# A change to a kernel

A Trainium2 kernel in raw Bass. Each change is traced through the code before it is run; then its result is given, and at the end why.

## The inputs

From the reference program:

~~~python
kernel_name = 'mk_flamingo_gated_d1_seqx_r4_c88f54'
~~~

The reference program's inputs, by name, type and shape:

~~~text
x: float32 [32, 112, 256]
ctx_1024: float32 [32, 375, 256]
g_xattn: float32 [1]
g_ffn: float32 [1]
L0_xattn_Wq: float32 [256, 256]
L0_xattn_bq: float32 [256]
L0_xattn_Wk: float32 [256, 256]
L0_xattn_bk: float32 [256]
L0_xattn_Wv: float32 [256, 256]
L0_xattn_bv: float32 [256]
L0_xattn_Wo: float32 [256, 256]
L0_xattn_bo: float32 [256]
L0_xattn_w1: float32 [64, 3]
L0_xattn_b1: float32 [64]
L0_xattn_w2: float32 [64, 64]
L0_xattn_b2: float32 [64]
L0_xattn_w3: float32 [1, 64]
L0_xattn_b3: float32 [1]
L0_ffn_w_gate: float32 [1024, 256]
L0_ffn_w_up: float32 [1024, 256]
L0_ffn_w_down: float32 [256, 1024]
~~~

## The kernel

This version passes the check below. Parts that the changes do not touch are left out, as marked.

~~~python
import math
from contextlib import ExitStack
import concourse.bass as bass
from concourse import mybir
F32 = mybir.dt.float32
BF16 = mybir.dt.bfloat16
ALU = mybir.AluOpType
ACT = mybir.ActivationFunctionType
AX = mybir.AxisListType
B, SQ, SK, D = 32, 112, 375, 256
H, DK = 16, 16
P = 128
C = D // P
HG = P // DK
KC = 3
KR = P
KEYS = [min(KR, SK - c * KR) for c in range(KC)]
SKP = KC * KR
VW = 32
F = 1024
FC = F // P
DH = 64
LOG_T_MIN, LOG_T_MAX = math.log(0.1), math.log(10.0)
EPS = 1e-5
ROUND = 1.5 * 2.0 ** 23
FLT_MAX = 3.4028234663852886e38
PARTS = 3
K_STACK = [0, 1, 2, 0, 1, 0]
STACK = len(K_STACK) * DK
MROW = STACK
SLOTS = 8
RING = 4
KRING = 6
CRING = 6
VRING = 3
SRING = 8
K_AHEAD = 2
Q_AHEAD = 2
V_LAG = 2
BACK = 26
O_LAG = 4
P_LAG = 5
LN_GROUPS = [(0, 1), (1, 4), (4, 10)]
HOMED = 4
LN2 = math.log(2.0)
TILES = B * SQ // P
GROUP = 2
EARLY_TILES = 22
EARLY_GROUPS = EARLY_TILES // GROUP
HRING, XRING = 3, 6
XSC_MIN = 1e-5 * math.sqrt(EPS)
GROUPS = TILES // GROUP
TAIL = SLOTS * B + 2
def gated_block(nc, x_d, ctx_d, cst, out_d):
    qbounce = nc.dram_tensor("qbounce", (KRING, PARTS, DK * H, SQ), BF16).ap()
    x2_d = nc.dram_tensor("x2_dram", (B, SQ, D), F32).ap()
# ... lines 57 to 59 left out
    with es:
        def sb(name, shape, dt=F32):
            return es.enter_context(nc.sbuf_tensor(name, shape, dt))
        def ps(name, shape, dt=F32):
            return es.enter_context(nc.psum_tensor(name, shape, dt))
        def sem(name):
            return es.enter_context(nc.semaphore(name))
        wq, wk, wv, wo = (sb(f"w{n}_sb", [P, C, D]) for n in "qkvo")
        bq, bk = sb("bq_sb", [P, C]), sb("bk_sb", [P, C])
# ... lines 69 to 72 left out
        gx, tg, ln2 = sb("gx_sb", [P, 1]), sb("tg_sb", [P, 1]), sb("ln2_sb", [P, 1])
        ident, identb = sb("ident_sb", [P, P]), sb("identb_sb", [P, P], BF16)
        hmask = sb("hmask_sb", [P, HG])
        st1, mv = sb("st1", [SQ, B, 6]), sb("mv", [SQ, B, 2])
        rstd, vpe, sdev = sb("rstd", [SQ, B]), sb("vpe", [P, B]), sb("sdev", [P, B])
        ctxt = sb("ctxt", [P, CRING, C, SK])
        xn, xnt = sb("xn", [SQ, D]), sb("xnt", [P, C, SQ])
        kp, qp = sb("kp", [P, 2, C, PARTS, SK], BF16), sb("qp", [P, 2, PARTS, C, SQ], BF16)
        kf, qf = sb("kf", [P, C, SK]), sb("qf", [P, C, SQ])
        room = sb("kst", [P, KRING * H * SKP // 2])
        stacks = room.ap().bitcast(BF16).rearrange("p (i h k) -> p i h k", i=KRING, h=H)
        kst = [stacks[0:MROW + PARTS, i] for i in range(KRING)]
# ... lines 85 to 99 left out
        rl, on, onn, ong = sb("rl", [SQ, H]), sb("on", [SQ, D]), sb("onn", [SQ, D]), sb("ong", [SQ, D])
# ... lines 101 to 103 left out
        LN_REST = LN_GROUPS[-1][1]
        PAIRS = (B - LN_REST) // 2
        x_in_pt = pt[0:SQ, :, :, :].rearrange("s a c q -> s (a c q)")
        passing = [x2[:, :, :], xt[0:SQ, :, :], xm[:, :, :]]
        def x_row(b):
            return x_in_pt[:, b * D:(b + 1) * D]
        FW = D * F // P
        gf, tgf, tgd = sb("gf_sb", [P, 1]), sb("tgf", [P, 1]), sb("tgd", [P, 1])
# ... lines 112 to 127 left out
        def roomy(ring, elements, bf16=False):
            first = room_at[0]
            each = elements // 2 if bf16 else elements
            room_at[0] = first + ring * each
            view = room.ap().bitcast(BF16) if bf16 else room.ap()
            scale = 2 if bf16 else 1
            return [view[:, scale * (first + i * each):scale * (first + (i + 1) * each)] for i in range(ring)]
# ... lines 135 to 137 left out
        def need(k):
            return (P * k + P - 1) // SQ
        def xqt(k):
            slot = k % EARLY_TILES
            home, at = (in_kp, slot) if slot < 17 else (in_kf, slot - 17)
            return home[:, at * D:(at + 1) * D].rearrange("p (c r) -> p c r", c=C)
        p_s = [ps(f"p_s{i}", [P, 2, 512]) for i in range(2)]
        p_t = [ps(f"p_t{i}", [P, 512]) for i in range(2)]
        p_o = ps("p_o", [P, 512])
        p_m = ps("p_m", [P, 512])
        RIDE, RIDE_H, RIDE_G = SK, H // 4 * SQ, H // 4 * SQ + 2 * H
# ... lines 149 to 154 left out
        OT_AT, XT_AT = 2, 0
        V_AT = {6: (0, V_LAG), 7: (1, V_LAG), 0: (2, V_LAG + 1)}
        V_COPY_AT = {7: (0, V_LAG), 0: (1, V_LAG + 1), 1: (2, V_LAG + 1)}
# ... lines 158 to 161 left out
        def st_home(r, i):
            return p_s[1][:, i, :] if r + BACK >= TAIL and r % 2 == 1 else p_t[i][:, :]
        def ride_of(t, m5):
            return last_ride if m5 == B - 1 else ride[t % 2]
        def p_xq(i):
            home = p_s[0].ap().bitcast(BF16).rearrange("p b k -> p (b k)") if i < EARLY_GROUPS else p_t[1].ap().bitcast(BF16)
            return home[:, 0:GROUP * D].rearrange("p (g c r) -> p g c r", g=GROUP, c=C)
        s_wk, s_wq, s_w = sem("s_k_weights"), sem("s_q_weights"), sem("s_weights")
        s_bk, s_k = sem("s_k_bias"), sem("s_ident")
# ... lines 171 to 173 left out
        s_kd = sem("s_k0_split_chain")
# ... lines 175 to 177 left out
        s_ctx = [sem(f"s_ctx{i}") for i in range(CRING)]
        s_pre, s_ln, s_lnq = sem("s_setup_dve"), sem("s_ln_dve"), sem("s_ln_sqrt")
        s_prp, s_pra = sem("s_setup_pool"), sem("s_setup_act")
        s_xn, s_xt, s_xtc = sem("s_xn"), sem("s_xt"), sem("s_xt_copied")
        s_kmm, s_kc, s_kx, s_kp2 = (sem(f"s_k_{i}") for i in ("projected", "copied", "split_chain", "split"))
        s_qmm, s_qc, s_qs, s_qx, s_qp2 = (sem(f"s_q_{i}") for i in ("projected", "copied", "summed", "split_chain", "split"))
        s_vmm, s_vc = sem("s_v_projected"), sem("s_v_copied")
        s_kst = [sem(f"s_kstack{i}") for i in range(KRING)]
# ... lines 186 to 195 left out
        s_gfl, s_abs, s_tot, s_tn, s_scl, s_wqx, s_fw = (sem(f"s_f_{i}") for i in (
            "gate_loaded", "abs_sums", "total", "totals_chain", "scaled", "levels_chain", "levels"))
# ... lines 198 to 206 left out
        WEIGHTS = 11
        PRP_ONES, PRP_ROWS, PRP_LN2, PRP_VA = 1, 3, 4, 4 + VRING
        WQ, IDB, TGBO, W1B = 2, 3, 4, 7
        WRAW_AT, ABS_AT, TOT_AT, VA_AT = (5, -4, 1), (11, 5, 8), 12, 17
        SCALE_AT, LEVELS_AT, SCALED = (16, 13, 14), (19, 14, 16), (3, 1, 2)
        PAIR_AT, PAIR_BN, PAIR_AGGR, ROWS_AT = 2, 6, 7, 9
        TN_TOT, TN_SCALE, TN_TGD = 2, 3, 4
        LN_DONE = 4 * len(LN_GROUPS)
        LN_VPE, LN_ALL = LN_DONE + 1, LN_DONE + 2
        LN_AT, LN_SQRT_AT, LN_RSTD_AT = (None, -15, -7), (None, -15, -7), (None, -15, -7)
        REST_VAR, REST_SQRT, REST_RSTD = PAIR_AT + 3 * PAIRS + 3, PAIR_AT + 3 * PAIRS + 4, PAIR_AT + 3 * PAIRS + 6
        def ln_group(x):
            return next(i for i, (first, end) in enumerate(LN_GROUPS) if first <= x < end)
        def pair_at(t, lag):
            j, off = divmod(t - PAIR_AT - lag, 3)
            return j if off == 0 and 0 <= j < PAIRS else None
        def count(per_batch, n, extra=0):
            return per_batch * n + extra
        def ring_count(per_use, n, ring):
            return per_use * (n // ring + 1)
        ORDER = ["V2", "Q", "K0", "OP", "K1", "OB", "V0", "V1"]
        OF = {"Q": Q_AHEAD, "V0": -V_LAG, "V1": -V_LAG, "V2": -V_LAG - 1, "OP": -P_LAG, "K0": K_AHEAD, "K1": K_AHEAD, "OB": -O_LAG}
        def active(piece, n):
            return 0 <= n + OF[piece] < B
        def emptied(piece, n):
            b = n + OF[piece]
            return {
                "Q": (s_qc, count(1, b, 1)),
                "V0": (s_vc, count(3, b, 1)), "V1": (s_vc, count(3, b, 2)), "V2": (s_vc, count(3, b, 3)),
                "K0": (s_kc, count(2, b, 1)), "K1": (s_kc, count(2, b, 2)),
                "OB": (s_on, count(1, b, 1)), "OP": (s_x2, count(1, b, 1)),
            }[piece]
        def before(piece, n):
            at = ORDER.index(piece)
            while n >= -K_AHEAD:
                at -= 1
                if at < 0:
                    n, at = n - 1, SLOTS - 1
                if n >= -K_AHEAD and active(ORDER[at], n):
                    return emptied(ORDER[at], n)
            return None
        def pair_of(n):
            return n % 2 == 0 and 2 <= n <= B
        BETWEEN = {SLOTS * (B + 3) + 4: 0, SLOTS * (B + 3) + 7: 1, SLOTS * (B + 4) + 2: 2, SLOTS * (B + 4) + 3: 3, SLOTS * (B + 4) + 7: 4, SLOTS * (B + 5) + 6: 5}
        X_AT, SQ_AT = TAIL, 7
        VAR_AT, SQRT_AT, RSTD_AT, RSTD_LATE = SLOTS * B + 6, SLOTS * B + 7, SLOTS * (B + 3) + 2, 18
        LATE_AT = {8: EARLY_GROUPS, 11: EARLY_GROUPS + 1, 14: EARLY_GROUPS + 2}
        def group_at(t, lag):
            i, odd = divmod(t - X_AT - lag, 2)
            return i if odd == 0 and 0 <= i < EARLY_GROUPS else None
        def timeline(slot, tile):
            for t in range(-SLOTS * K_AHEAD, SLOTS * (B + P_LAG + 1) + 7):
                slot(t)
                if t in BETWEEN:
                    tile(BETWEEN[t])
            for s in range(len(BETWEEN), TILES + 6):
                tile(s)
        block = es.enter_context(nc.Block())
        @block.sync
        def _(sp):
            def load_ctx(b):
                sp.dma_start(ctxt[:, b % CRING], ctx_d[b].rearrange("(c p) k -> p c k", p=P)).then_inc(s_ctx[b % CRING], 16)
            def load_xa(b):
                sp.dma_start(xa[:, b % 2, :], x_d[b]).then_inc(s_xa[b % 2], 16)
            def load_w(dst, name, done):
                sp.dma_start(dst[:, :, :], cst[name].rearrange("(c p) o -> p c o", p=P)).then_inc(done, 16)
            def load_x(i):
                first, end = LN_GROUPS[i]
                sp.dma_start(x_in_pt[:, first * D:end * D].rearrange("s (b d) -> s b d", d=D), x_d[first:end].rearrange("b s d -> s b d")).then_inc(s_xs[i], 16)
# ... lines 276 to 281 left out
            load_ctx(2)
            def load_pair(j):
                if j >= len(passing):
                    sp.wait_ge(s_pbn, count(1, j - len(passing), 1))
                b = LN_REST + 2 * j
                sp.dma_start(passing[j % len(passing)], x_d[b:b + 2].rearrange("b s d -> s b d")).then_inc(s_xp[j % len(passing)], 16)
            def stack_k(f, c):
                sp.wait_ge(s_kp2, count(2, f, c + 1))
                for i, part in enumerate(K_STACK):
                    dst = kst[f % KRING][i * DK:(i + 1) * DK].rearrange("d (h c) k -> d h c k", c=C)[:, :, c, 0:SK]
                    sp.dma_start(dst, kp[:, f % 2, c, part, :]).then_inc(s_kst[f % KRING], 16)
            def bounce_q(f):
                sp.wait_ge(s_qp2, count(1, f, 1))
                sp.dma_start(qbounce[f % KRING].rearrange("r (p c) q -> p r (c q)", c=C),
                             qp[:, f % 2].rearrange("p r c q -> p r (c q)")).then_inc(s_qd, 16)
            def load_group(i):
                if i >= 2:
                    sp.wait_ge(s_gx, count(4, i - 2, 1))
                for g in range(GROUP):
                    k = GROUP * i + g
                    sp.dma_start(xl[:, i % 2, g, :], x2_rows[P * k:P * (k + 1)]).then_inc(s_gl[i % 2], 16)
            def slot(t):
# ... lines 304 to 307 left out
                        sp.wait_ge(s_vmm, count(3, n + 3 - CRING, 3))
                    load_ctx(n + 3)
                if p == 3 and 0 <= n - 1 < B:
                    b = n - 1
                    sp.wait_ge(s_mtc, count(1, b, 1))
                    sp.dma_start(qst[b % KRING][MROW:MROW + PARTS], nmt[:, :]).then_inc(s_mrow, 16)
                if p == 4 and 0 <= f < B:
                    bounce_q(f)
                if p == 5 and HOMED <= n + 4 < B:
                    sp.wait_ge(s_xn, count(1, n + 4 - 2, 1))
                    load_xa(n + 4)
                if p == 5 and 0 <= n - 4 < B:
                    m = n - 4
# ... lines 321 to 323 left out
                        sp.wait_ge(s_pbn, PAIRS - 2)
                    sp.dma_start(xm[:, m % 2, :], x_d[m]).then_inc(s_xm[m % 2], 16)
                if p == 5 and 0 <= n - P_LAG < B:
                    m5 = n - P_LAG
                    sp.wait_ge(s_x2, count(1, m5, 1))
                    sp.dma_start(x2_d[m5], x2[:, m5 % 2, :]).then_inc(s_x2d[m5 % 2], 16)
                if p == 6 and 0 <= f < B:
                    if f >= KRING:
                        sp.wait_ge(s_st, count(2 * SLOTS, f - KRING, 2 * SLOTS))
                    stack_k(f, 0)
                if p == 0 and 0 <= n + 1 < B:
                    stack_k(n + 1, 1)
                if p == 7 and 0 <= f < B:
                    sp.wait_ge(s_qd, count(16, f, 16))
                    for row, first in ((0, 0), (3, 1), (5, 2)):
                        src = qbounce[f % KRING][first:PARTS].rearrange("r (d h) q -> (r d) (h q)", d=DK)
                        dst = qst[f % KRING][row * DK:(row + PARTS - first) * DK].rearrange("p h q -> p (h q)")
                        sp.dma_start(dst, src).then_inc(s_qst[f % KRING], 16)
                for i, name in enumerate(("wgt", "wut", "wdt")):
                    if t == WRAW_AT[i]:
                        if i == 0:
                            sp.wait_ge(s_xn, HOMED)
                            sp.wait_ge(s_ln, LN_DONE - 3)
                        sp.dma_start(wraw[i], cst[name].rearrange("(c p) o -> p c o", p=P)).then_inc(s_wl[i], 16)
                j = pair_at(t, 0)
                if j is not None:
                    load_pair(j)
                if 1 <= t - ROWS_AT + 1 < KRING:
                    if t == ROWS_AT:
                        sp.wait_ge(s_prp, PRP_ROWS)
                    sp.dma_start(kst[t - ROWS_AT + 1][MROW:MROW + PARTS], kst[0][MROW:MROW + PARTS]).then_inc(s_ones, 16)
                b = n - P_LAG - 1
                if p == 6 and 0 <= b < B:
# ... lines 357 to 386 left out
        @block.gpsimd
        def _(pool):
            nc.gpsimd.memset(ones, 1.0).then_inc(s_prp, 1)
            pool.wait_ge(s_prp, PRP_ONES)
            nc.gpsimd.memset(stacks[0:MROW + PARTS, :, :, SK:SKP].rearrange("p i h k -> p (i h) k"), 0.0).then_inc(s_prp, 1)
            pool.wait_ge(s_prp, PRP_ONES + 1)
            nc.gpsimd.memset(kst[0][MROW:MROW + PARTS, :, 0:SK], 1.0).then_inc(s_prp, 1)
            pool.wait_ge(s_prp, PRP_ROWS)
            nc.gpsimd.memset(ln2[:, :], LN2).then_inc(s_prp, 1)
            pool.wait_ge(s_prp, PRP_LN2)
            def split_k(b, c):
                pool.wait_ge(s_kc, count(2, b, c + 1))
                if b >= 2:
                    pool.wait_ge(s_kst[(b - 2) % KRING], ring_count(192, b - 2, KRING))
                hi, mid, lo = (kp[:, b % 2, c, i] for i in range(PARTS))
                done = count(6, b, 3 * c) if b == 0 else count(6, b, 3 * c - 3)
                nc.gpsimd.tensor_scalar(hi, kf[:, c], 1.0, 0.0, ALU.mult, ALU.add).then_inc(s_kx, 1)
                pool.wait_ge(s_kx, done + 1)
                nc.gpsimd.tensor_tensor(kf[:, c], kf[:, c], hi, ALU.subtract).then_inc(s_kx, 1)
                pool.wait_ge(s_kx, done + 2)
                nc.gpsimd.tensor_scalar(mid, kf[:, c], 1.0, 0.0, ALU.mult, ALU.add).then_inc(s_kx, 1)
                pool.wait_ge(s_kx, done + 3)
                nc.gpsimd.tensor_tensor(lo, kf[:, c], mid, ALU.subtract).then_inc(s_kp2, 1)
            def split_q(b):
                pool.wait_ge(s_qc, count(1, b, 1))
# ... lines 412 to 417 left out
                pool.wait_ge(s_qs, count(1, b, 1))
                nc.gpsimd.tensor_tensor(qf[:, :, :], qf[:, :, :], hi, ALU.subtract).then_inc(s_qx, 1)
                pool.wait_ge(s_qx, done + 2)
                nc.gpsimd.tensor_scalar(mid, qf[:, :, :], 1.0, 0.0, ALU.mult, ALU.add).then_inc(s_qx, 1)
# ... lines 422 to 424 left out
            def slot(t):
# ... lines 426 to 457 left out
                if p == 2 and pair_of(n):
# ... lines 459 to 461 left out
                    def upto(i):
                        pool.wait_ge(s_fx, 9 * (j - 1) + i)
# ... lines 464 to 468 left out
                    nc.gpsimd.tensor_scalar(fe[:, :], me, even / odd, 0.0, ALU.mult, ALU.add).then_inc(s_fx, 1)
                    nc.gpsimd.tensor_tensor(fb[:, :], me, mo, ALU.subtract).then_inc(s_fx, 1)
                    upto(1)
                    nc.gpsimd.tensor_tensor(fa[:, :], fe[:, :], mo, ALU.add).then_inc(s_fx, 1)
                    upto(3)
                    nc.gpsimd.tensor_scalar(fe[:, :], fb[:, :], even * odd / SK, 0.0, ALU.mult, ALU.add).then_inc(s_fx, 1)
                    nc.gpsimd.tensor_tensor(fc[:, :], ve, vo, ALU.add).then_inc(s_fx, 1)
                    nc.gpsimd.tensor_tensor(prod[:, :, :], sumq[:, t0:t0 + 2, :], sumk[:, t0:t0 + 2, :], ALU.mult).then_inc(s_fx, 1)
# ... lines 477 to 484 left out
                    j = n // 2
                    pool.wait_ge(s_fr, j)
                    nc.gpsimd.tensor_tensor(fd[:, :], fa[:, :], fa[:, :], ALU.mult).then_inc(s_feat, 1)
                    pool.wait_ge(s_feat, 2 * j - 1)
                    pool.wait_ge(s_fx, 9 * j)
                    nc.gpsimd.tensor_tensor(fd[:, :], fd[:, :], fc[:, :], ALU.mult).then_inc(s_feat, 1)
                if p == 5 and 0 < n + 3 < B:
                    x = n + 3
                    pool.wait_ge(s_ln, LN_ALL if x >= LN_REST else 4 * ln_group(x) + 4)
                    pool.wait_ge(s_xt, count(1, x))
                    if x >= HOMED:
                        pool.wait_ge(s_xa[x % 2], ring_count(16, x - HOMED, 2))
                    nc.gpsimd.tensor_scalar(xn[:, :], xa[:, x % 2, :] if x >= HOMED else x_row(x), mv[:, x, 0:1], rstd[:, x:x + 1], ALU.subtract, ALU.mult).then_inc(s_xn, 1)
                if p == 4 and 0 <= n + K_AHEAD < B:
                    split_k(n + K_AHEAD, 0)
# ... lines 500 to 534 left out
        def _(dve):
            steps = [0]
            def chain(ins, done, at):
                steps[0] += 1
                ins.then_inc(done, 1)
                dve.wait_ge(done, at)
            def ln_stats(i):
                first, end = LN_GROUPS[i]
                dve.wait_ge(s_xs[i], 16)
                for b in range(first, end):
                    last = nc.vector.bn_stats(st1[:, b], x_row(b))
                chain(last, s_ln, count(4, i, 1))
                for b in range(first, end):
                    last = nc.vector.bn_aggr(mv[:, b], st1[:, b])
                chain(last, s_ln, count(4, i, 2))
                chain(nc.vector.tensor_scalar(vpe[0:SQ, first:end], mv[:, first:end, 1], EPS, None, ALU.add), s_ln, count(4, i, 3))
            def ln_rstd(i):
                first, end = LN_GROUPS[i]
                dve.wait_ge(s_lnq, i + 1)
                chain(nc.vector.reciprocal(rstd[:, first:end], sdev[0:SQ, first:end]), s_ln, count(4, i, 4))
# ... lines 555 to 559 left out
            chain(nc.vector.tensor_scalar(bq[:, :], bq[:, :], 0.25, None, ALU.mult), s_pre, WQ)
            def split_first_q():
                lo, mid, hi = (qp[:, 0, i] for i in range(PARTS))
                chain(nc.vector.tensor_copy(hi, qf[:, :, :]), s_qx, 1)
                dve.wait_ge(s_qs, 1)
                chain(nc.vector.tensor_tensor(qf[:, :, :], qf[:, :, :], hi, ALU.subtract), s_qx, 2)
                chain(nc.vector.tensor_copy(mid, qf[:, :, :]), s_qx, 3)
                nc.vector.tensor_tensor(lo, qf[:, :, :], mid, ALU.subtract).then_inc(s_qp2, 1)
            def split_first_k():
                hi, mid, lo = (kp[:, 0, 1, i] for i in range(PARTS))
                dve.wait_ge(s_kc, 2)
                chain(nc.vector.tensor_copy(hi, kf[:, 1]), s_kd, 1)
                chain(nc.vector.tensor_tensor(kf[:, 1], kf[:, 1], hi, ALU.subtract), s_kd, 2)
                chain(nc.vector.tensor_copy(mid, kf[:, 1]), s_kd, 3)
                dve.wait_ge(s_kp2, 1)
                nc.vector.tensor_tensor(lo, kf[:, 1], mid, ALU.subtract).then_inc(s_kp2, 1)
            def setup(t):
                for i in range(1, len(LN_GROUPS)):
                    if t == LN_AT[i]:
                        ln_stats(i)
                    if t == LN_RSTD_AT[i]:
                        ln_rstd(i)
                if t == -11:
                    split_first_k()
                if t == -6:
                    dve.wait_ge(s_k, 16)
                    chain(nc.vector.tensor_copy(identb[:, :], ident[:, :]), s_pre, IDB)
                if t == 13:
                    dve.wait_ge(s_w, 16 * WEIGHTS)
# ... lines 589 to 593 left out
                if j is not None:
                    b = LN_REST + 2 * j
                    dve.wait_ge(s_xp[j % len(passing)], ring_count(16, j, len(passing)))
                    for i in range(2):
                        last = nc.vector.bn_stats(st1[:, b + i], passing[j % len(passing)][:, i, :])
# ... lines 599 to 612 left out
            def slot(t):
                n, p = divmod(t, SLOTS)
                m, m5 = n - O_LAG, n - P_LAG
                def copy_v(b, ch):
                    if ch == 0 and b == 0:
                        dve.wait_ge(s_prp, PRP_VA)
                    if ch == 0 and b >= VRING:
                        dve.wait_ge(s_pv, count(4, b - VRING, 4))
                    dve.wait_ge(s_vmm, count(3, b, ch + 1))
                    nc.vector.tensor_tensor(va[b % VRING][0:KEYS[ch], ch, :, 0:DK], p_m[0:KEYS[ch], 0:D].rearrange("k (h d) -> k h d", d=DK),
                                            bv[0:KEYS[ch], :].rearrange("k (h d) -> k h d", d=DK), ALU.add).then_inc(s_vc, 1)
                i = group_at(t, 4)
                if i is not None:
# ... lines 626 to 630 left out
                if p == 2 and 0 <= n + Q_AHEAD < B:
                    b = n + Q_AHEAD
                    dve.wait_ge(s_qmm, count(1, b, 1))
                    if b > 0:
                        dve.wait_ge(s_qp2, count(1, b))
                    nc.vector.tensor_tensor(qf[:, :, :], p_m[:, 0:C * SQ].rearrange("p (c q) -> p c q", c=C),
                                            bq[:, :].unsqueeze(2).to_broadcast([P, C, SQ]), ALU.add).then_inc(s_qc, 1)
                    dve.wait_ge(s_qc, count(1, b, 1))
                    nc.vector.tensor_reduce(sumq[:, b % SRING, :], qf[:, :, :], axis=AX.X, op=ALU.add).then_inc(s_qs, 1)
                    if b == 0:
                        split_first_q()
                if p == 4 and 0 <= m5 < B:
                    dve.wait_ge(s_op, count(1, m5, 1))
                    dve.wait_ge(s_xb, count(1, m5, 1))
                    if m5 >= 2:
                        dve.wait_ge(s_x2d[m5 % 2], ring_count(16, m5 - 2, 2))
                    nc.vector.scalar_tensor_tensor(out=x2[:, m5 % 2, :], in0=p_m[0:SQ, 0:D], scalar=tg[0:SQ, 0:1], in1=xm[:, m5 % 2, :],
                                                   op0=ALU.mult, op1=ALU.add).then_inc(s_x2, 1)
                if p == 6 and 0 <= m < B:
                    ob = p_m[0:SQ, 0:H * VW].rearrange("q (h v) -> q h v", v=VW)
                    dve.wait_ge(s_ob, count(1, m, 1))
                    nc.vector.reciprocal(rl[:, :], ob[:, :, DK]).then_inc(s_rl, 1)
                    dve.wait_ge(s_rl, count(1, m, 1))
                    if m > 0:
                        dve.wait_ge(s_ong, count(1, m))
                    nc.vector.tensor_tensor(on[:, :].rearrange("q (h d) -> q h d", d=DK), ob[:, :, 0:DK],
                                            rl[:, :].unsqueeze(2).to_broadcast([SQ, H, DK]), ALU.mult).then_inc(s_on, 1)
                if p == 4 and pair_of(n):
                    j = n // 2
# ... lines 660 to 714 left out
            def rows_var(first, end, j):
                dve.wait_ge(s_ag, end)
                nc.vector.tensor_scalar(vpe2[:, first:end], mv2[:, first:end, 1], EPS, None, ALU.add).then_inc(s_ln2, 1)
            def rows_scale(first, end, j):
                dve.wait_ge(s_sq2, j + 1)
                nc.vector.reciprocal(rstd2[:, first:end], sdev2[:, first:end]).then_inc(s_ln2, 1)
                dve.wait_ge(s_ln2, count(3, j, 2))
                dve.wait_ge(s_gx, count(4, end // GROUP))
                nc.vector.tensor_tensor(rstd2[:, first:end], rstd2[:, first:end], xsc[:, first:end], ALU.mult).then_inc(s_ln2, 1)
                dve.wait_ge(s_ln2, count(3, j, 3))
                nc.vector.tensor_scalar(gsc[:, first:end], rstd2[:, first:end], wtot[:, 0:1], None, ALU.mult).then_inc(s_gs, 1)
                nc.vector.tensor_scalar(usc[:, first:end], rstd2[:, first:end], wtot[:, 1:2], None, ALU.mult).then_inc(s_gs, 1)
# ... lines 727 to 744 left out
            def quant_group(i):
                dve.wait_ge(s_gr, count(1, i, 1))
                if i == 0:
                    dve.wait_ge(s_qd, 16 * B)
                if i >= 2:
                    dve.wait_ge(s_gt, count(1, i - 2, 1))
                nc.vector.tensor_scalar(fxq[:, i % 2], fxn[:, i % 2], -ROUND, 127.0, ALU.add, ALU.min).then_inc(s_gq, 1)
            def copy_group(i):
                dve.wait_ge(s_gt, count(1, i, 1))
                if i == 0:
                    dve.wait_ge(s_kp2, count(2, B - 1, 2))
                    for b in (B - 2, B - 1):
                        dve.wait_ge(s_kst[b % KRING], ring_count(192, b, KRING))
                for g in range(GROUP):
                    k = GROUP * i + g
                    if k >= EARLY_TILES:
                        dve.wait_ge(s_u, count(1, k - EARLY_TILES, 1))
                    last = nc.vector.tensor_copy(xqt(k), p_xq(i)[:, g])
                last.then_inc(s_gc, 1)
# ... lines 764 to 800 left out
        def _(act):
            def load_w(dst, name, done):
                act.dma_start(dst[:, :, :], cst[name].rearrange("(c p) o -> p c o", p=P)).then_inc(done, 16)
            def load(dst, name, done):
                act.dma_start(dst[:, :], cst[name]).then_inc(done, 16)
            def root(first, end):
                nc.scalar.activation(sdev[0:SQ, first:end], vpe[0:SQ, first:end], ACT.Sqrt).then_inc(s_lnq, 1)
            load_w(wk, "wkt", s_wk)
            load_w(wq, "wqt", s_wq)
            load(bq, "bq", s_wq)
            load(bk, "bk", s_bk)
            act.wait_ge(s_ln, 3)
            root(*LN_GROUPS[0])
            load(gx, "gx", s_gfl)
            load(gf, "gf", s_gfl)
            def slot(t):
                n, p = divmod(t, SLOTS)
                m, f = n - O_LAG, n + K_AHEAD
                for i in range(1, len(LN_GROUPS)):
                    if t == LN_SQRT_AT[i]:
                        act.wait_ge(s_ln, count(4, i, 3))
                        root(*LN_GROUPS[i])
                if t == 0:
                    act.wait_ge(s_gfl, 32)
                    nc.scalar.activation(tg[:, :], gx[:, :], ACT.Tanh).then_inc(s_pra, 1)
                    nc.scalar.activation(tgf[:, :], gf[:, :], ACT.Tanh).then_inc(s_pra, 1)
                if t == -9:
                    for dst, name in ((w2t, "w2t"), (w3b, "w3b"), (b1, "b1"), (b2, "b2"), (b3, "b3"), (hmask, "hmask")):
                        load(dst, name, s_w)
                if t == 1:
                    load_w(wv, "wvt", s_w)
                if t == 2:
                    load(bv, "bv", s_w)
# ... lines 834 to 839 left out
                if p in (3, 5) and 0 <= f < B:
                    c = (p - 3) // 2
                    if f == 0 and c == 0:
                        act.wait_ge(s_bk, 16)
                    act.wait_ge(s_kmm, count(2, f, c + 1))
                    if f > 0:
                        act.wait_ge(s_kp2, count(2, f - 1, c + 1))
                    nc.scalar.activation(kf[:, c], p_m[:, 0:SK], ACT.Identity, bias=bk[:, c:c + 1],
                                         accum_out=sumk[:, f % SRING, c:c + 1]).then_inc(s_kc, 1)
                if p == 7 and pair_of(n):
                    act.wait_ge(s_h2, n // 2)
                    if n > 2:
                        act.wait_ge(s_h3, n // 2 - 1)
                    nc.scalar.activation(hid2[:, :], t_h2, ACT.Gelu, bias=b2[:, 0:1]).then_inc(s_g2, 1)
                if t == REST_SQRT:
                    act.wait_ge(s_ln, LN_VPE)
                    root(LN_REST, B)
                if t == SQRT_AT:
                    act.wait_ge(s_ln2, 1)
                    nc.scalar.activation(sdev2[:, 0:EARLY_TILES], vpe2[:, 0:EARLY_TILES], ACT.Sqrt).then_inc(s_sq2, 1)
                for i in range(3):
# ... lines 861 to 863 left out
                    if t == SCALE_AT[i]:
                        act.wait_ge(s_tn, TN_SCALE)
                        nc.scalar.activation(wraw[i], wraw[i], ACT.Copy, scale=wscale[:, i:i + 1], bias=ROUND).then_inc(s_scl, 1)
                if p == 0 and pair_of(n - 1):
                    act.wait_ge(s_h3, (n - 1) // 2)
# ... lines 869 to 922 left out
            def round_group(i):
                act.wait_ge(s_gx, count(4, i, 4))
                for g in range(GROUP):
                    k = GROUP * i + g
                    last = nc.scalar.activation(fxn[:, i % 2, g], fxn[:, i % 2, g], ACT.Copy, scale=xinv[:, k:k + 1], bias=ROUND)
                last.then_inc(s_gr, 1)
            def tile(s):
# ... lines 930 to 937 left out
                if 0 <= n < TILES:
                    act.wait_ge(s_hinv, count(1, n, 1))
                    if n >= HRING:
                        act.wait_ge(s_hq, count(1, n - HRING, 1))
                    nc.scalar.activation(hr[n % HRING], hh[n % 2], ACT.Copy, scale=hinv[:, n:n + 1], bias=ROUND).then_inc(s_hr, 1)
                n = s - 3
                if 0 <= n < TILES:
# ... lines 945 to 951 left out
                    act.wait_ge(s_ln2, 4)
                    nc.scalar.activation(sdev2[:, EARLY_TILES:TILES], vpe2[:, EARLY_TILES:TILES], ACT.Sqrt).then_inc(s_sq2, 1)
            timeline(slot, tile)
        @block.tensor
        def _(pe):
            pe.wait_ge(s_prp, PRP_ONES)
            for _ in range(14):
                nc.tensor.matmul(p_t[0][:, 0:P], ones, ones, start=True, stop=True)
            def take(piece, n):
                free = before(piece, n)
                if free is not None:
                    pe.wait_ge(*free)
            def slot(t):
                n, p = divmod(t, SLOTS)
                m, m5, f = n - O_LAG, n - P_LAG, n + K_AHEAD
                mm = nc.tensor.matmul
                if t >= 2:
                    pe.wait_ge(s_e1, min(t - 1, SLOTS * B))
                if p == OT_AT and 0 <= m5 < B:
# ... lines 971 to 978 left out
                if p == XT_AT and 0 <= n + Q_AHEAD < B:
# ... lines 980 to 982 left out
                    else:
                        pe.wait_ge(s_xtc, count(1, x))
                    pe.wait_ge(s_xn, count(1, x, 1))
                    for c in range(C):
                        last = nc.tensor.transpose(ride[t % 2][:, c, :], xn[:, c * P:(c + 1) * P], ident[0:SQ, 0:SQ])
                    last.then_inc(s_xt, 1)
                if 0 <= t < SLOTS * B:
                    if p == 0:
                        pe.wait_ge(s_kst[n % KRING], ring_count(192, n, KRING))
                        pe.wait_ge(s_qst[n % KRING], ring_count(48, n, KRING))
                    for i in range(2):
                        h = 2 * p + i
                        last = mm(p_s[t % 2][0:SQ, i, 0:SK], qst[n % KRING][0:STACK, h, :], kst[n % KRING][0:STACK, h, 0:SK], start=True, stop=True)
# ... lines 996 to 1059 left out
                if p == 3 and active("OP", n):
                    take("OP", n)
                    pe.wait_ge(s_otc, count(1, m5, 1))
                    for k in range(C):
                        last = mm(p_m[0:SQ, 0:D], ot[:, k, :], wo[:, k, :], start=(k == 0), stop=(k == C - 1))
                    last.then_inc(s_op, 1)
                if p in (2, 4) and active("K0", n):
                    c = (p - 2) // 2
                    take(f"K{c}", n)
                    if c == 0:
                        if f == 0:
                            pe.wait_ge(s_wk, 16)
                        pe.wait_ge(s_ctx[f % CRING], ring_count(16, f, CRING))
                    for k in range(C):
                        last = mm(p_m[:, 0:SK], wk[:, k, c * P:(c + 1) * P], ctxt[:, f % CRING, k, :], start=(k == 0), stop=(k == C - 1))
                    last.then_inc(s_kmm, 1)
                if p == 5 and active("OB", n):
                    take("OB", n)
# ... lines 1078 to 1085 left out
                if 0 <= r < SLOTS * B:
                    nr, pr = divmod(r, SLOTS)
                    if pr == 0:
                        pe.wait_ge(s_mrow, count(16, nr, 16))
                        if nr == 0:
                            pe.wait_ge(s_prp, PRP_ROWS)
                            pe.wait_ge(s_ones, 16 * (KRING - 1))
                            pe.wait_ge(s_tn, 1)
# ... lines 1094 to 1116 left out
            def transpose_group(i):
                pe.wait_ge(s_gq, count(1, i, 1))
                if i > 0:
                    pe.wait_ge(s_gc, count(1, i))
                for g in range(GROUP):
                    for c in range(C):
                        last = nc.tensor.transpose(p_xq(i)[:, g, c, :], fxq[:, i % 2, g, c * P:(c + 1) * P], identb[:, :])
                last.then_inc(s_gt, 1)
            def product(dst, wm, n):
                for hf in range(2):
                    for k in range(C):
                        last = nc.tensor.matmul(dst[:, hf, :], xqt(n)[:, k, :], wq8[wm][:, k * F + hf * 512:k * F + (hf + 1) * 512],
                                                start=(k == 0), stop=(k == C - 1))
                return last
# ... lines 1131 to 1173 left out
def kernel(x, ctx_1024, g_xattn, g_ffn, L0_xattn_Wq, L0_xattn_bq, L0_xattn_Wk, L0_xattn_bk, L0_xattn_Wv, L0_xattn_bv,
# ... lines 1175 to 1179 left out
    def rows(a, n=P):
        a = np.asarray(a).reshape(-1)
        return np.broadcast_to(a, (n, a.size))
    def by_tile(w):
        w = np.asarray(w)
        return w.reshape(HG, C, DK, -1).transpose(1, 2, 0, 3).reshape(D, -1)
    arrays = {
# ... lines 1187 to 1196 left out
        "ident": np.eye(P, dtype=np.float32), "hmask": np.tile(np.eye(HG, dtype=np.float32), (DK, 1)),
# ... lines 1198 to 1200 left out
    aps = {k[:-5]: nc.dram_tensor(k, a.shape, mybir.dt.from_np(a.dtype), kind="ExternalInput").ap() for k, a in arrays.items()}
    out = nc.dram_tensor("out_dram", (B, SQ, D), F32, kind="ExternalOutput").ap()
# ... lines 1203 to 1205 left out
~~~

## The check

Each version is built for the chip and then run in the instruction-level simulator with its race detector on. The run must end, and the outputs must be finite and agree with the reference within bounds. A version can fail by a data race, a semaphore race, a deadlock, NaN or inf, wrong values, a read of memory that it has not written, or a refusal by the build. The simulator fills memory that was never written with NaN and refuses most reads of bytes that still belong to an earlier tile.

## Change 1, to the kernel above

~~~diff
--- before.py
+++ after.py
@@ -24,6 +24,7 @@
 EPS = 1e-5
 ROUND = 1.5 * 2.0 ** 23
 FLT_MAX = 3.4028234663852886e38
+TWO_ONES = 1.0 + 0x3F80 / 2.0 ** 23
 PARTS = 3
 K_STACK = [0, 1, 2, 0, 1, 0]
 STACK = len(K_STACK) * DK
@@ -213,7 +214,8 @@
         TN_TOT, TN_SCALE, TN_TGD = 2, 3, 4
         LN_DONE = 4 * len(LN_GROUPS)
         LN_VPE, LN_ALL = LN_DONE + 1, LN_DONE + 2
-        LN_AT, LN_SQRT_AT, LN_RSTD_AT = (None, -15, -7), (None, -15, -7), (None, -15, -7)
+        LN_AT, LN_SQRT_AT, LN_RSTD_AT = (None, -16, -6), (None, -13, -4), (None, -16, -4)
+        FIRST_STACK, X2_AT = -10, -8
         REST_VAR, REST_SQRT, REST_RSTD = PAIR_AT + 3 * PAIRS + 3, PAIR_AT + 3 * PAIRS + 4, PAIR_AT + 3 * PAIRS + 6
         def ln_group(x):
             return next(i for i, (first, end) in enumerate(LN_GROUPS) if first <= x < end)
@@ -226,6 +228,9 @@
             return per_use * (n // ring + 1)
         ORDER = ["V2", "Q", "K0", "OP", "K1", "OB", "V0", "V1"]
         OF = {"Q": Q_AHEAD, "V0": -V_LAG, "V1": -V_LAG, "V2": -V_LAG - 1, "OP": -P_LAG, "K0": K_AHEAD, "K1": K_AHEAD, "OB": -O_LAG}
+        FIRST, FIRST_KEYS = 2, {-16: (0, 0), -8: (0, 1), -6: (1, 0), -4: (1, 1)}
+        def k_home(f, c):
+            return p_t[c] if f < FIRST else p_m
         def active(piece, n):
             return 0 <= n + OF[piece] < B
         def emptied(piece, n):
@@ -242,7 +247,7 @@
                 at -= 1
                 if at < 0:
                     n, at = n - 1, SLOTS - 1
-                if n >= -K_AHEAD and active(ORDER[at], n):
+                if n >= -K_AHEAD and active(ORDER[at], n) and not (ORDER[at] in ("K0", "K1") and n + K_AHEAD < FIRST):
                     return emptied(ORDER[at], n)
             return None
         def pair_of(n):
@@ -285,6 +290,14 @@
                     sp.wait_ge(s_pbn, count(1, j - len(passing), 1))
                 b = LN_REST + 2 * j
                 sp.dma_start(passing[j % len(passing)], x_d[b:b + 2].rearrange("b s d -> s b d")).then_inc(s_xp[j % len(passing)], 16)
+            def stack_first():
+                for i, part in sorted(enumerate(K_STACK), key=lambda s: s[1]):
+                    if i == part:
+                        sp.wait_ge(*((s_kx, 1), (s_kx, 3), (s_kp2, 1))[part])
+                    if i == 1:
+                        bounce_q(0)
+                    dst = kst[0][i * DK:(i + 1) * DK].rearrange("d (h c) k -> d h c k", c=C)[:, :, 0, 0:SK]
+                    sp.dma_start(dst, kp[:, 0, 0, part, :]).then_inc(s_kst[0], 16)
             def stack_k(f, c):
                 sp.wait_ge(s_kp2, count(2, f, c + 1))
                 for i, part in enumerate(K_STACK):
@@ -311,7 +324,7 @@
                     b = n - 1
                     sp.wait_ge(s_mtc, count(1, b, 1))
                     sp.dma_start(qst[b % KRING][MROW:MROW + PARTS], nmt[:, :]).then_inc(s_mrow, 16)
-                if p == 4 and 0 <= f < B:
+                if p == 4 and 0 < f < B:
                     bounce_q(f)
                 if p == 5 and HOMED <= n + 4 < B:
                     sp.wait_ge(s_xn, count(1, n + 4 - 2, 1))
@@ -327,11 +340,13 @@
                     m5 = n - P_LAG
                     sp.wait_ge(s_x2, count(1, m5, 1))
                     sp.dma_start(x2_d[m5], x2[:, m5 % 2, :]).then_inc(s_x2d[m5 % 2], 16)
-                if p == 6 and 0 <= f < B:
+                if t == FIRST_STACK:
+                    stack_first()
+                if p == 6 and 0 < f < B:
                     if f >= KRING:
                         sp.wait_ge(s_st, count(2 * SLOTS, f - KRING, 2 * SLOTS))
                     stack_k(f, 0)
-                if p == 0 and 0 <= n + 1 < B:
+                if p == 0 and 0 < n + 1 < B:
                     stack_k(n + 1, 1)
                 if p == 7 and 0 <= f < B:
                     sp.wait_ge(s_qd, count(16, f, 16))
@@ -390,12 +405,14 @@
             pool.wait_ge(s_prp, PRP_ONES)
             nc.gpsimd.memset(stacks[0:MROW + PARTS, :, :, SK:SKP].rearrange("p i h k -> p (i h) k"), 0.0).then_inc(s_prp, 1)
             pool.wait_ge(s_prp, PRP_ONES + 1)
-            nc.gpsimd.memset(kst[0][MROW:MROW + PARTS, :, 0:SK], 1.0).then_inc(s_prp, 1)
+            nc.gpsimd.memset(room[MROW:MROW + PARTS, 0:H * SKP // 2], TWO_ONES).then_inc(s_prp, 1)
             pool.wait_ge(s_prp, PRP_ROWS)
             nc.gpsimd.memset(ln2[:, :], LN2).then_inc(s_prp, 1)
             pool.wait_ge(s_prp, PRP_LN2)
             def split_k(b, c):
                 pool.wait_ge(s_kc, count(2, b, c + 1))
+                if b == 1 and c == 0:
+                    pool.wait_ge(s_kp2, 2)
                 if b >= 2:
                     pool.wait_ge(s_kst[(b - 2) % KRING], ring_count(192, b - 2, KRING))
                 hi, mid, lo = (kp[:, b % 2, c, i] for i in range(PARTS))
@@ -488,7 +505,7 @@
                     pool.wait_ge(s_feat, 2 * j - 1)
                     pool.wait_ge(s_fx, 9 * j)
                     nc.gpsimd.tensor_tensor(fd[:, :], fd[:, :], fc[:, :], ALU.mult).then_inc(s_feat, 1)
-                if p == 5 and 0 < n + 3 < B:
+                if (p == 5 and n >= 0 or t == X2_AT) and 1 < n + 3 < B:
                     x = n + 3
                     pool.wait_ge(s_ln, LN_ALL if x >= LN_REST else 4 * ln_group(x) + 4)
                     pool.wait_ge(s_xt, count(1, x))
@@ -579,7 +596,11 @@
                         ln_stats(i)
                     if t == LN_RSTD_AT[i]:
                         ln_rstd(i)
-                if t == -11:
+                if t == -16:
+                    dve.wait_ge(s_xt, 1)
+                    nc.vector.tensor_scalar(xn[:, :], x_row(1), mv[:, 1, 0:1], rstd[:, 1:2], ALU.subtract, ALU.mult).then_inc(s_xn, 1)
+                if t == -8:
+                    split_first_q()
                     split_first_k()
                 if t == -6:
                     dve.wait_ge(s_k, 16)
@@ -637,8 +658,6 @@
                                             bq[:, :].unsqueeze(2).to_broadcast([P, C, SQ]), ALU.add).then_inc(s_qc, 1)
                     dve.wait_ge(s_qc, count(1, b, 1))
                     nc.vector.tensor_reduce(sumq[:, b % SRING, :], qf[:, :, :], axis=AX.X, op=ALU.add).then_inc(s_qs, 1)
-                    if b == 0:
-                        split_first_q()
                 if p == 4 and 0 <= m5 < B:
                     dve.wait_ge(s_op, count(1, m5, 1))
                     dve.wait_ge(s_xb, count(1, m5, 1))
@@ -805,26 +824,31 @@
                 act.dma_start(dst[:, :], cst[name]).then_inc(done, 16)
             def root(first, end):
                 nc.scalar.activation(sdev[0:SQ, first:end], vpe[0:SQ, first:end], ACT.Sqrt).then_inc(s_lnq, 1)
+            def stack_first():
+                act.wait_ge(s_prp, PRP_ONES + 1)
+                for i, part in sorted(enumerate(K_STACK), key=lambda s: s[1]):
+                    if i == part:
+                        act.wait_ge(*((s_kd, 1), (s_kd, 3), (s_kp2, 2))[part])
+                    dst = kst[0][i * DK:(i + 1) * DK].rearrange("d (h c) k -> d h c k", c=C)[:, :, 1, 0:SK]
+                    act.dma_start(dst, kp[:, 0, 1, part, :]).then_inc(s_kst[0], 16)
             load_w(wk, "wkt", s_wk)
+            load(bk, "bk", s_bk)
             load_w(wq, "wqt", s_wq)
             load(bq, "bq", s_wq)
-            load(bk, "bk", s_bk)
             act.wait_ge(s_ln, 3)
             root(*LN_GROUPS[0])
-            load(gx, "gx", s_gfl)
-            load(gf, "gf", s_gfl)
             def slot(t):
                 n, p = divmod(t, SLOTS)
                 m, f = n - O_LAG, n + K_AHEAD
-                for i in range(1, len(LN_GROUPS)):
-                    if t == LN_SQRT_AT[i]:
-                        act.wait_ge(s_ln, count(4, i, 3))
-                        root(*LN_GROUPS[i])
+                if t == FIRST_STACK:
+                    stack_first()
                 if t == 0:
                     act.wait_ge(s_gfl, 32)
                     nc.scalar.activation(tg[:, :], gx[:, :], ACT.Tanh).then_inc(s_pra, 1)
                     nc.scalar.activation(tgf[:, :], gf[:, :], ACT.Tanh).then_inc(s_pra, 1)
-                if t == -9:
+                if t == -2:
+                    load(gx, "gx", s_gfl)
+                    load(gf, "gf", s_gfl)
                     for dst, name in ((w2t, "w2t"), (w3b, "w3b"), (b1, "b1"), (b2, "b2"), (b3, "b3"), (hmask, "hmask")):
                         load(dst, name, s_w)
                 if t == 1:
@@ -844,8 +868,12 @@
                     act.wait_ge(s_kmm, count(2, f, c + 1))
                     if f > 0:
                         act.wait_ge(s_kp2, count(2, f - 1, c + 1))
-                    nc.scalar.activation(kf[:, c], p_m[:, 0:SK], ACT.Identity, bias=bk[:, c:c + 1],
+                    nc.scalar.activation(kf[:, c], k_home(f, c)[:, 0:SK], ACT.Identity, bias=bk[:, c:c + 1],
                                          accum_out=sumk[:, f % SRING, c:c + 1]).then_inc(s_kc, 1)
+                for i in range(1, len(LN_GROUPS)):
+                    if t == LN_SQRT_AT[i]:
+                        act.wait_ge(s_ln, count(4, i, 3))
+                        root(*LN_GROUPS[i])
                 if p == 7 and pair_of(n):
                     act.wait_ge(s_h2, n // 2)
                     if n > 2:
@@ -955,12 +983,22 @@
         @block.tensor
         def _(pe):
             pe.wait_ge(s_prp, PRP_ONES)
-            for _ in range(14):
+            for _ in range(9):
                 nc.tensor.matmul(p_t[0][:, 0:P], ones, ones, start=True, stop=True)
             def take(piece, n):
                 free = before(piece, n)
                 if free is not None:
                     pe.wait_ge(*free)
+            def first_key(f, c):
+                if f == 0 and c == 0:
+                    pe.wait_ge(s_wk, 16)
+                if c == 0:
+                    pe.wait_ge(s_ctx[f], 16)
+                if f > 0:
+                    pe.wait_ge(s_kc, count(2, f - 1, c + 1))
+                for k in range(C):
+                    last = nc.tensor.matmul(p_t[c][:, 0:SK], wk[:, k, c * P:(c + 1) * P], ctxt[:, f, k, :], start=(k == 0), stop=(k == C - 1))
+                last.then_inc(s_kmm, 1)
             def slot(t):
                 n, p = divmod(t, SLOTS)
                 m, m5, f = n - O_LAG, n - P_LAG, n + K_AHEAD
@@ -986,6 +1024,8 @@
                     for c in range(C):
                         last = nc.tensor.transpose(ride[t % 2][:, c, :], xn[:, c * P:(c + 1) * P], ident[0:SQ, 0:SQ])
                     last.then_inc(s_xt, 1)
+                    if t in FIRST_KEYS:
+                        first_key(*FIRST_KEYS[t])
                 if 0 <= t < SLOTS * B:
                     if p == 0:
                         pe.wait_ge(s_kst[n % KRING], ring_count(192, n, KRING))
@@ -1063,12 +1103,12 @@
                     for k in range(C):
                         last = mm(p_m[0:SQ, 0:D], ot[:, k, :], wo[:, k, :], start=(k == 0), stop=(k == C - 1))
                     last.then_inc(s_op, 1)
-                if p in (2, 4) and active("K0", n):
+                if t in FIRST_KEYS and p != XT_AT:
+                    first_key(*FIRST_KEYS[t])
+                if p in (2, 4) and f >= FIRST and active("K0", n):
                     c = (p - 2) // 2
                     take(f"K{c}", n)
                     if c == 0:
-                        if f == 0:
-                            pe.wait_ge(s_wk, 16)
                         pe.wait_ge(s_ctx[f % CRING], ring_count(16, f, CRING))
                     for k in range(C):
                         last = mm(p_m[:, 0:SK], wk[:, k, c * P:(c + 1) * P], ctxt[:, f % CRING, k, :], start=(k == 0), stop=(k == C - 1))
~~~

### Trace

1. The hunks, in order.
- `TWO_ONES`: new constant.
- `LN_AT`, `LN_SQRT_AT`, `LN_RSTD_AT` become (-16,-6), (-13,-4), (-16,-4). `FIRST_STACK` = -10 and `X2_AT` = -8 are new.
- `FIRST_KEYS`, `k_home`: key projections of batches 0 and 1 go to `p_t[c]`. `before` skips those K pieces.
- SP: `stack_first` sends six DMAs for c=0 and holds `bounce_q(0)`; the ordinary calls drop f=0.
- Pool: the ones memset goes through `room` in fp32; `split_k(1,0)` gains a wait; xn1 leaves Pool and xn2 moves to -8.
- DVE: xn1 at -16; `split_first_q` and `split_first_k` at -8.
- ACT: its own `stack_first` for c=1, `bk` loaded earlier, gate and small loads at -2, roots moved after the key copy.
- PE: 9 warm-up matmuls, `first_key` at -16, -8, -6, -4.

2. Constant and memset. bf16 1.0 is 0x3F80, so a pair is 0x3F803F80: exponent 127, mantissa 0x003F80, hence 1 + 0x3F80/2^23, exact in fp32. One stack is 16*384 = 6144 bf16 = 3072 fp32, which is `0:H * SKP // 2`, exactly `kst[0]`. Rows are 96..98. The memset also covers columns 375..383, zeroed before. The zero memset is ordered first by `pool.wait_ge(s_prp, PRP_ONES + 1)`.

3. Do ones in those pads change results? The pad keys have zero in rows 0..95, so their shifted score was 0 and becomes minus the row maximum. A score of 0 would already exponentiate to 1, so the passing code must exclude the pads from sums; V is written only in `0:KEYS[ch]`. The new value stays finite for ordinary scores. The PV lines are left out, so this rests partly on inference. The row copies to the other stacks still wait `PRP_ROWS`.

4. LN group 1 on DVE at -16. `ln_stats(1)` waits `s_xs[1]` and takes `s_ln` to 5, 6, 7; `ln_rstd(1)` waits `s_lnq` 2. ACT issues that root at -13, after its key copy, which waits `s_kmm` 1. PE makes kmm 1 at -16 after the x0 transposes; these need `s_xn` 1, from before DVE's timeline in left-out lines. No cycle appears. `s_ln` then reaches 8.

5. xn1. Who still reads `xn`? PE's transpose of x0; `dve.wait_ge(s_xt, 1)` covers it. `x_row(1)`, `mv` and `rstd` are ordered by the chained waits. `s_xn` becomes 2. Pool at t=-8 has n=-1, x=2: it waits `s_ln` 4*1+4 = 8 and `s_xt` 2, which PE gives at -8 from xn1. At t=5, x=3. The old slots -11 and -3 are refused by `n >= 0`, so every x from 2 is written once. The two engines' increments are ordered through `s_xt`.

6. PE with `p_t`. (0,0) at -16 writes `p_t[0]` after warm-up on the same engine; the Trainium skill states that matmuls complete in program order. (0,1) at -8 writes `p_t[1]`. (1,0) at -6 waits `s_kc` 1, (1,1) at -4 waits `s_kc` 2: exactly the copies that empty those banks. ACT reading one `p_t` bank while PE writes the other is allowed: the collision rule in the skill's PSUM page is by bank and quadrant. Each output is 375 fp32, inside a bank. ctx 0 and 1 are awaited at c=0.

7. Can a later `p_t` write overtake ACT's reads for batch 1? K1 at n=0 (t=6) takes `before`: OP inactive, K0 active with f=2, so `s_kc` 5. That covers kc 3 and 4. Printed later uses start at t=26; `TOT_AT` is 12. Closed for the printed uses.

8. `p_m` without those keys. Q at n=-1 walks back past excluded K1 and K0 to Q at n=-2: `s_qc` 1. Q at n=0 gets `s_qc` 2. K0 at n=0 gets `s_qc` 3. In the middle, n=10, the exclusion is false. Each previous occupant of `p_m` is awaited.

9. ACT order: key copy -13 (kmm 1), root 1, key copy -11 (kmm 2), `stack_first` -10. kmm 2 needs PE at -8, which needs xn1 and `s_xtc` 1; the copier lines are partly left out. xn1 needs only the root at -13. If the copier is ACT, its x0 copy has only x0 to await. No loop in the printed waits.

10. Splits at -8 on DVE. `split_first_q` waits `s_qs` 1, before Q1 at -6, which itself waits `s_qp2` 1, so `qf` survives. `split_first_k` waits kc 2 (ACT -11) and `s_kp2` 1 (Pool at -12). ACT at -10 waits `s_kd` 1, `s_kd` 3, `s_kp2` 2: none depends on a later ACT instruction. ACT copy (1,0) waits kp2 1, copy (1,1) kp2 2, so `kf` is not overwritten early.

11. SP `stack_first`. Sorted order is i = 0,3,5,1,4,2, waiting `s_kx` 1, `s_kx` 3, `s_kp2` 1. Those are the completions of hi, mid and lo for c=0. `bounce_q(0)` waits `s_qp2` 1 from DVE -8; SP's next need, `s_qd` 16 at -9, comes after it. bounce 1 is issued at -4, after that full wait, so the `s_qd` counts cannot mix.

12. `s_kst[0]`: 6 DMAs from SP and 6 from ACT give 192, and PE waits the full 192. The skill's DMA page warns that partial counts prove nothing; only the whole total is used. The next increments wait for `s_st`. `split_k(2,·)` waits 192, so both queues have read `kp[:,0]`. Destinations differ in c. ACT's DMAs are ordered after the pad zeroing by `act.wait_ge(s_prp, PRP_ONES + 1)`; SP's are ordered through Pool's `s_kx`.

13. Is `s_kp2` still unambiguous? Pool gives 1, DVE gives 2 after waiting 1, and Pool's 3 comes after the new wait for 2. `s_kx` for b=1 starts at done = 3, matching Pool's three earlier increments. The `s_kp2` order is total.

14. Group 2. DVE stats at -6 give `s_ln` 9..11; ACT root at -4 waits 11; DVE at -4 waits `s_lnq` 3 and gives 12. SP's `wraw[0]` load at t=5 still waits `s_xn` 4 and `s_ln` 9. The other `wraw` loads have no such wait; their homes are left out.

15. ACT loads. `s_wq` still totals 32, and `s_bk` stays separate and is awaited at f=0. `gx` and `gf` at -2 precede the `s_gfl` 32 wait at t=0. The six small loads still count into `s_w`, and the printed DVE wait for all 11 is at t=13.

16. Forecast: no fault follows from the printed lines. The riskiest new access is the reuse of `p_t[c]` for batch 1 and then by later work; `pe.wait_ge(s_kc, count(2, f - 1, c + 1))` and the `s_kc` 5 wait at t=6 close it. What remains open is small and lies in left-out lines. The version should pass.

Verdict before the run: it passes the check (chance of passing: 87 in 100).

### Result

The version passed the check. It also gave the right result on a Trainium2 chip.

## Why change 1 passed

A near version failed with a data race:

~~~text
RaceCondition: Single-core race (core 0)
WRITE(kst) without proper synchronization with prior op WRITE(kst) which is Pool instruction #6, but this WRITE is only synchronized with Pool instructions through #5. The current op is SDMA packets on HWDGE queue of Activation (qActDynamicHW) engines 0,1,2,3,4,5,6,7,8,9,10,11,12,13,14,15 (#4 on engine 0).
The two writes touch different bytes of one aligned 4-byte SBUF block, which the hardware read-modify-writes as a unit.
Prior Instruction I-1295 :  PL Memset wait:S[s_setup_pool]>=1 out=[dt.bfloat16@kst_set+375:[[36864, 99], [384, 96], [1, 9]]] mode=Const constant=0  update:S[s_setup_pool]++1
[cut]
~~~

From that version to this one:

~~~diff
--- before.py
+++ after.py
@@ -826,4 +826,5 @@
                 nc.scalar.activation(sdev[0:SQ, first:end], vpe[0:SQ, first:end], ACT.Sqrt).then_inc(s_lnq, 1)
             def stack_first():
+                act.wait_ge(s_prp, PRP_ONES + 1)
                 for i, part in sorted(enumerate(K_STACK), key=lambda s: s[1]):
                     if i == part:
~~~

The easiest place to break is ACT's new `stack_first`. The Pool memset clears `stacks[0:MROW + PARTS, :, :, SK:SKP]`, columns 375 to 383. The DMAs write columns 0 to 374 of rows 0 to 95. In bf16, column 374 is bytes 748–749 and column 375 is bytes 750–751 of each 768-byte head row, so both writers touch the word 748–751. The message gives the rule: such a block is read, modified and written as a unit.

`act.wait_ge(s_prp, PRP_ONES + 1)` keeps the order, because count 2 is that memset's completion. The near version lacks only this line, and its message blames Pool instruction #6, the `out=...+375` memset, against a DMA on the Activation queue. That DMA is likely the first part-0 copy, which waits only for `(s_kd, 1)`. That is a DVE increment made before `dve.wait_ge(s_kp2, 1)`, so nothing there implies that the memset ended.

SP's copies wait for `(s_kx, 1)`, which Pool gives after its own `s_prp` waits. Before the change all stacking ran on SP behind `s_kp2`, whose first increment is Pool's; that protected both halves. The simulator shows the near version's race; its effect on a chip is not run.

The trace in hindsight. Step 12 decided it: it named the ACT wait for the pad zeroing and SP's path through `s_kx`, though not the shared word. Step 7 is false in "K1 at n=0 (t=6)": PE issues K1 at `p in (2, 4)`, so t=4. Step 16 repeats it in "the `s_kc` 5 wait at t=6". The count 5 is right. Step 3 rested on an inference about the left-out PV lines, step 4 on a left-out source of `s_xn` 1, steps 7 and 9 on unprinted `p_t` uses and `s_xtc` copier, and step 14 left the other `wraw` homes open. The pass shows no fault from these in the tested run, the ones in the pads included.

To carry over. When DMAs move to another issuing queue, check that the new queue's waits ahead of them imply every earlier engine write sharing a 4-byte SBUF word with them; here an odd SK of 375 bf16 columns made the pad memset a neighbour in the same word.
